# A change to a kernel

A Trainium2 kernel in raw Bass. Each change is traced through the code before it is run; then its result is given, and at the end why.

## The inputs

The reference program's inputs, by name, type and shape:

~~~text
x: float32 [32, 32, 512]
ctx_1024: float32 [32, 257, 512]
mask_BxS2_bf0: bool [32, 257]
L0_xattn_Wq: float32 [512, 1024]
L0_xattn_bq: float32 [1024]
L0_xattn_Wk: float32 [512, 1024]
L0_xattn_bk: float32 [1024]
L0_xattn_Wv: float32 [512, 1024]
L0_xattn_bv: float32 [1024]
L0_xattn_Wo: float32 [1024, 512]
L0_xattn_bo: float32 [512]
L0_attn_w_qkv: float32 [3072, 512]
L0_attn_w_gate: float32 [1024, 512]
L0_attn_w_out: float32 [512, 1024]
L0_ffn_gate_w: float32 [64, 512]
L0_ffn_w_gate: float32 [64, 384, 512]
L0_ffn_w_up: float32 [64, 384, 512]
L0_ffn_w_down: float32 [64, 512, 384]
L1_xattn_Wq: float32 [1024, 512]
L1_xattn_bq: float32 [1024]
L1_xattn_Wk: float32 [1024, 512]
L1_xattn_bk: float32 [1024]
L1_xattn_Wv: float32 [1024, 512]
L1_xattn_bv: float32 [1024]
L1_xattn_Wo: float32 [512, 1024]
L1_xattn_bo: float32 [512]
L1_attn_Wq: float32 [512, 512]
L1_attn_Wk: float32 [512, 512]
L1_attn_Wv: float32 [512, 512]
L1_attn_Wo: float32 [512, 512]
L1_ffn_W_experts: float32 [8, 512, 512]
L1_ffn_b_experts: float32 [8, 512]
L1_ffn_W_router: float32 [8, 512]
L1_ffn_b_router: float32 [8]
~~~

## The kernel

This version passes the check below. Parts that the changes do not touch are left out, as marked.

~~~python
from contextlib import ExitStack, contextmanager
import concourse.bass as bass
from concourse import mybir
F32 = mybir.dt.float32
BF16 = mybir.dt.bfloat16
I32 = mybir.dt.int32
U32 = mybir.dt.uint32
U8 = mybir.dt.uint8
ALU = mybir.AluOpType
ACT = mybir.ActivationFunctionType
AX = mybir.AxisListType
P = 128
B, S, D = 32, 32, 512
TILES = B * S // P
SEQS = P // S
KD = D // P
NCTX = 257
TAIL = NCTX - S
H = 16
DH = 64
HD = H * DH
BANK = 512
EXPERTS, TOPK, CAP, INTER = 64, 8, 128, 384
EXPERTS1, TOPK1 = 8, 2
SLOTS = 4
ROUND = 8
EW = KD * INTER * 2 + INTER // P * D
MASKED = -1e30
APART = -3e38
EPS = 1e-5
INFO = 6
NOWHERE = 4096
UNSEEN = 1024
class Count:
    def __init__(self):
        self.n, self.i, self.per = 0, None, 0
    def add(self, k=1):
        self.n += k
    def value(self, back=0):
        n = self.n - back
        return n if self.i is None else self.i * self.per + n
@contextmanager
def rounds(eng, n, per):
    starts = [c.n for c, _ in per]
    with eng.Fori(0, n) as i:
        for c, k in per:
            c.i, c.per = i, k
        yield i
    for (c, k), start in zip(per, starts):
        assert c.n == start + k, (c.n - start, k)
        c.i, c.per, c.n = None, 0, start + k * n
def wait(eng, sem, value):
    if not isinstance(value, int) or value > 0:
        eng.wait_ge(sem, value)
class Counts:
    def __init__(self):
        self.xn, self.proj, self.tp, self.p, self.sm = Count(), Count(), Count(), Count(), Count()
        self.s, self.o, self.rest, self.ctxh = Count(), Count(), Count(), Count()
        self.gate, self.sel, self.wmat, self.route = Count(), Count(), Count(), Count()
        self.tail = [Count(), Count()]
        self.ctxT, self.ctxr, self.vlast = [Count(), Count()], [Count(), Count()], Count()
class Attention:
    def __init__(self, name, dh, loads, cross=False, gated=False, rope=False):
        self.name, self.dh, self.loads = name, dh, loads
        self.cross, self.gated, self.rope = cross, gated, rope
# ... lines 66 to 73 left out
        self.places = [c * self.rows + r for r in range(self.rows) for c in range(H // self.rows)]
        self.order = [0, 2, 1, 3] if self.rows == 2 else [0, 1, 2, 3]
        self.per_proj = self.parts + len(self.early) + len(self.late) + 1
        self.per_tp = 4 + 2 * self.halves + 2
def build(nc, t):
    with ExitStack() as ctx:
        def sb(name, words, dt=F32):
            return ctx.enter_context(nc.sbuf_tensor(name, [P, words], dt))[:, :]
        def sem(name):
            return ctx.enter_context(nc.semaphore(name))
        def carve(buf, base, *sizes):
            for n in sizes:
                assert base + n <= buf.shape[1], (base, n)
                yield buf[:, base:base + n]
                base += n
# ... lines 89 to 91 left out
        small = sb("small", 1240)
        ident = sb("ident", P)
        psum = ctx.enter_context(nc.psum_tensor("psum", [P, 8 * BANK], F32))[:, :]
        bank = [psum[:, n * BANK:(n + 1) * BANK] for n in range(8)]
        PROJ, SCORE, TP = 0, 2, 6
        W = KD * HD
        wq0, wk0, wv0, wo0 = carve(arena, 0, W, W, W, W)
        wgate0, wout0 = carve(arena, 0, W, W)
        wqkv0, bq0, bk0, bv0, bo0 = carve(arena, 17408, 3 * W, HD, HD, HD, D)
        slots = list(carve(arena, 2 * W, *[EW] * SLOTS))
        wk1, wv1, qp, ut = carve(arena, 0, W, W, KD * H * P, KD * H * P)
        wo1, wq1, bo1 = carve(arena, 24576, W, W, D)
        W1 = KD * D
        rope, alibi = carve(arena, 0, 4 * D, H * P)
        awv1, awo1, awq1, awk1 = carve(arena, 24576, W1, W1, W1, W1)
        (wexp1,) = carve(arena, 2 * W, EXPERTS1 * W1)
        xn, xnT = carve(work, 0, D, D)
        (ctxh, q, k, v, gate, qT, kT, s, pT, tail0, tail1, rest) = carve(
            work, 2 * D, D, HD, HD, HD, HD, HD, HD, H * P, H * P, KD * TAIL, KD * TAIL, D)
        tail = [tail0, tail1]
        o, oT = s[:, 0:HD], pT[:, 0:HD]
        vrest = gate
        router0, iota64, tokens, tri, ones = carve(arena, 32768, KD * EXPERTS, EXPERTS, TILES * 3, P // 2, P // 2)
        (logit, prob, sel, ranked, chosen, wsel, wrest, eq, selb, cumb, posm, slotinfo, iota128,
         onehot0, onehot1, xg0, xg1, xgT0, xgT1, gtanh, hid0, hid1, y0, y1,
         stats_all, mv_all, var_all, half_all, root_all, step_all) = carve(
            work, 2 * D, EXPERTS, EXPERTS, EXPERTS, TOPK, TOPK, EXPERTS, EXPERTS, TOPK * EXPERTS,
            EXPERTS // 2, EXPERTS // 2, TILES * EXPERTS, TILES * EXPERTS * INFO // 2, CAP,
            TILES * CAP // 2, TILES * CAP // 2, D, D, D, D, INTER, INTER, INTER, D, D,
            6 * TILES, 2 * TILES, TILES, TILES, TILES, TILES)
        chosen_u = chosen.bitcast(U32)
        selb, cumb, slotinfo, tri, ones = (b.bitcast(BF16) for b in (selb, cumb, slotinfo, tri, ones))
        onehot, xg, xgT = [onehot0.bitcast(BF16), onehot1.bitcast(BF16)], [xg0, xg1], [xgT0, xgT1]
        hid, y = [hid0, hid1], [y0, y1]
        (q1, qT1, o1, p1, pT1, ctxT0, ctxr0, ctxT1, ctxr1, vlast, bq1, bk1, bv1) = carve(
            work, 2 * D, HD, HD, HD, SEQS * NCTX, 2 * SEQS * P, *[KD * NCTX, 2 * D] * 2, HD, HD, HD, HD)
        ctxT, ctxr = [ctxT0, ctxT1], [ctxr0, ctxr1]
        oT1, qk = qT1, o1
        ctx_last = p1[:, 0:KD * B]
        router1, wmat, wT, bexp, brouter, iota8, logit1, prob1, pick, ranked1, chosen1 = carve(
            work, 2 * D, KD * EXPERTS1, P, P, D, *[EXPERTS1] * 7)
        def some(n, at=[0]):
            at[0] += n
            assert at[0] <= 1240, at
            return small[:, at[0] - n:at[0]]
        stats, mv, var, half, root, step = some(6), some(2), some(1), some(1), some(1), some(1)
        negmax, total, inv, restp = some(H), some(H), some(H), some(H)
        blockmask, causal, apart = some(P), some(P), some(P)
        keymask = some(TILES * S)
        keymask_u8 = some(TILES * S // 4)
        csum = some(KD * SEQS)
        top, rsum, rinv = some(1), some(1), some(1)
        gidx, sidx, wslot = carve(keymask_u8, 2 * H, ROUND, ROUND, ROUND)
        fidx, empty, zero, held = some(1), some(1), some(1), some(1)
        ctok, crow, negc = some(H), some(H), some(SEQS)
        ends = restp[:, 0:2 * SEQS]
        tok_ends = keymask_u8[:, 0:2 * H]
        xn_d = nc.dram_tensor("xn_rows", (B * S, D), F32, kind="Internal").ap()
        x_d = nc.dram_tensor("x_rows", (B * S, D), F32, kind="Internal").ap()
        vlast_d = nc.dram_tensor("last_values", (B, HD), F32, kind="Internal").ap()
# ... lines 152 to 154 left out
                                         "k1", "v1", "q1", "o1", "ctx_last", "bias_q1", "bias1", "bo1", "rope", "alibi", "aq1", "ak1", "av1", "ao1",
                                         "tables1", "experts1")}
        s_ctxh, s_tail_used = sem("ctx_head_loaded"), sem("ctx_tail_summed")
        s_tail = [sem("ctx_tail_even_loaded"), sem("ctx_tail_odd_loaded")]
        s_rest = sem("ctx_rest_ready")
        s_ready = sem("small_tables_ready")
        s_xn = sem("xn_ready")
        s_proj, s_proj_free = sem("projection_full"), sem("projection_taken")
        s_tp, s_tp_free = sem("transposed_full"), sem("transposed_taken")
        s_s, s_sm, s_p = sem("scores_full"), sem("scores_masked"), sem("probs_ready")
        s_o, s_o_ready = sem("output_full"), sem("output_ready")
        s_gate, s_gate_tanh = sem("gate_ready"), sem("gate_tanh_ready")
        s_end = {n: sem("finished_" + n) for n in ("xattn0", "attn0", "moe0", "xattn1", "attn1")}
        s_out = sem("stored")
        s_xn_d, s_x_d, s_x_back = sem("xn_rows_written"), sem("x_rows_written"), [sem("x_tile0_back"), sem("x_back")]
        s_logit, s_exp, s_sel = sem("logits_ready"), sem("routing_exp_ready"), sem("choice_ready")
        s_ew = [sem(f"expert_weights_{j}") for j in range(SLOTS)]
        s_onehot, s_idx, s_slot = sem("onehot_ready"), sem("slots_full"), sem("slots_ready")
        s_gather = [sem("gathered_even"), sem("gathered_odd")]
        s_xgt, s_xgt_free = sem("slots_turned"), sem("slots_turned_taken")
        s_g, s_gu, s_gtanh, s_h = sem("gate_full"), sem("up_full"), sem("expert_tanh_ready"), sem("hidden_ready")
        s_y, s_y_ready = sem("down_full"), sem("down_ready")
        s_scatter = sem("scattered")
        s_ctxT = [sem("ctx_columns_even"), sem("ctx_columns_odd")]
        s_ctxr = [sem("ctx_rows_even"), sem("ctx_rows_odd")]
        s_vlast_d, s_vlast = sem("last_values_written"), sem("last_values_loaded")
        s_held = sem("held")
        s_wmat, s_final = sem("expert_shares_ready"), sem("tile_final")
        xattn0 = Attention("xattn0", DH, {"q": "q0", "k": "k0", "v": "v0", "out": "o0"}, cross=True)
        attn0 = Attention("attn0", DH, {"q": "qkv0", "gate": "gate0", "out": "out0"}, gated=True)
        attn1 = Attention("attn1", D // H, {"q": "aq1", "k": "ak1", "v": "av1", "out": "ao1"}, rope=True)
        weights = {(attn1, "q"): awq1, (attn1, "k"): awk1, (attn1, "v"): awv1, (attn1, "out"): awo1, (xattn0, "q"): wq0, (xattn0, "k"): wk0, (xattn0, "v"): wv0, (xattn0, "rest"): wv0,
                   (xattn0, "out"): wo0, (attn0, "gate"): wgate0, (attn0, "out"): wout0}
        for n, which in enumerate("qkv"):
            weights[attn0, which] = wqkv0[:, n * W:(n + 1) * W]
        def moving(st, which, half_):
            w = weights[st, which].rearrange("p (k n) -> p k n", k=KD)
            return w[:, :, half_ * BANK:(half_ + 1) * BANK]
        block = ctx.enter_context(nc.Block())
        ROUTE_PROJ, CROSS_PROJ = 4, 3 + H
        CROSS_TILE = CROSS_PROJ + SEQS * 4 + 3
        def pe_project(pe, c, emit, banks=2):
            wait(pe, s_proj_free, c.proj.value(banks - 1))
            emit(bank[PROJ + c.proj.n % banks]).then_inc(s_proj, 1)
            c.proj.add()
        def pe_transpose(pe, c, pieces):
            wait(pe, s_tp_free, c.tp.value(1))
            to = bank[TP + c.tp.n % 2]
            for j, src in enumerate(pieces):
                done = nc.tensor.transpose(to[:, j * P:(j + 1) * P], src, ident[:, :])
            done.then_inc(s_tp, 1)
            c.tp.add()
        def pe_turn_xn(pe, c, parts, banks=2):
            c.xn.add()
            wait(pe, s_xn, c.xn.value())
            n = KD // parts
            for part in range(parts):
                def emit(to):
                    for j in range(n):
                        at = (part * n + j) * P
                        done = nc.tensor.transpose(to[:, j * P:(j + 1) * P], xn[:, at:at + P], ident[:, :])
                    return done
                pe_project(pe, c, emit, banks)
        def attention_pe(pe, st, c):
            def projections(blocks, first=False):
                for which, half_ in blocks:
                    if first and half_ == 0 and which in st.loads:
                        pe.wait_ge(s_w[st.loads[which]], 16)
                    src = xnT
                    if st.cross and which in "kv":
                        src = ctxh
                    if st.cross and which == "k" and half_ == 0:
                        c.ctxh.add(16)
                        wait(pe, s_ctxh, c.ctxh.value())
                    if which == "rest":
                        src = rest
                        if half_ == 0:
                            c.rest.add()
                            wait(pe, s_rest, c.rest.value())
                    w = moving(st, which, half_)
                    def emit(to):
                        for j in range(KD):
                            done = nc.tensor.matmul(to, src[:, j * P:(j + 1) * P], w[:, j, :],
                                                    start=(j == 0), stop=(j == KD - 1))
                        return done
                    pe_project(pe, c, emit)
            def turn_probs():
                for g in st.order:
                    c.p.add()
                    wait(pe, s_p, c.p.value())
                    pe_transpose(pe, c, [s[:, (4 * g + j) * P:(4 * g + j + 1) * P] for j in range(4)])
            def first_half(first=False):
                pe_turn_xn(pe, c, st.parts)
                if not first:
                    turn_probs()
                wait(pe, s_proj_free, c.proj.value())
                projections(st.early, first)
            def turn_qk():
                wait(pe, s_proj_free, c.proj.value(len(st.late)))
                for src in (q, k):
                    for half_ in range(st.halves):
                        pe_transpose(pe, c, [src[:, (half_ * 4 + j) * P:(half_ * 4 + j + 1) * P] for j in range(4)])
                return c.tp.value()
            def scores(turned):
                wait(pe, s_tp_free, turned)
                for h in range(H):
                    ch, off = divmod(h * st.dh, P)
                    n = st.places.index(h)
                    done = nc.tensor.matmul(bank[SCORE + n // 4][:, n % 4 * P:(n % 4 + 1) * P],
                                            qT[off:off + st.dh, ch * P:(ch + 1) * P],
                                            kT[off:off + st.dh, ch * P:(ch + 1) * P], start=True, stop=True)
                    if n % 4 == 3:
                        done.then_inc(s_s, 1)
            def values():
                for m, g in enumerate(st.order):
                    wait(pe, s_tp_free, c.tp.value(3 - m))
                    for n in range(4 * g, 4 * g + 4):
                        at = st.places[n] * st.dh
                        done = nc.tensor.matmul(bank[SCORE + at // BANK][:, at % BANK:at % BANK + st.dh],
                                                pT[:, n * P:(n + 1) * P], v[:, at:at + st.dh], start=True, stop=True)
                done.then_inc(s_o, 1)
            def turn_out():
                c.o.add()
                wait(pe, s_o_ready, c.o.value())
                n = st.chunks // 2
                for part in range(2):
                    pe_transpose(pe, c, [o[:, (part * n + j) * P:(part * n + j + 1) * P] for j in range(n)])
            def project_out():
                wait(pe, s_tp_free, c.tp.value())
                w = weights[st, "out"].rearrange("p (k n) -> p k n", k=st.chunks)
                def emit(to):
                    for j in range(st.chunks):
                        done = nc.tensor.matmul(to, oT[:, j * P:(j + 1) * P], w[:, j, :],
                                                start=(j == 0), stop=(j == st.chunks - 1))
                    return done
                pe_project(pe, c, emit)
# ... lines 291 to 310 left out
        def route_pe(pe, c):
            def tile():
                pe_turn_xn(pe, c, 2)
                wait(pe, s_proj_free, c.proj.value())
                def logits(to):
                    for j in range(KD):
                        done = nc.tensor.matmul(to[:, 0:EXPERTS], xnT[:, j * P:(j + 1) * P],
                                                router0[:, j * EXPERTS:(j + 1) * EXPERTS], start=(j == 0), stop=(j == KD - 1))
                    return done
                def positions(to):
                    nc.tensor.matmul(to[:, 0:EXPERTS], tri, selb, start=True, stop=False)
                    return nc.tensor.matmul(to[:, 0:EXPERTS], ones, cumb, start=False, stop=True)
                pe_project(pe, c, logits)
                c.sel.add()
                wait(pe, s_sel, c.sel.value())
                pe_project(pe, c, positions)
            pe.wait_ge(s_w["tables0"], 16 * TABLES0)
            tile()
            with rounds(pe, TILES - 1, [(c.xn, 1), (c.proj, ROUTE_PROJ), (c.sel, 1)]):
                tile()
        def experts_pe(pe, c):
            def slots_of(e, r):
                wait(pe, s_onehot, ROUND * r + e + 1)
                wait(pe, s_slot, ROUND * r + e)
                info = slotinfo.rearrange("p (t e n) -> p t e n", t=TILES, e=EXPERTS)
                for j in range(TILES):
                    at = ROUND * r + e
                    if isinstance(at, int):
                        rhs = info[:, j, at, :]
                    else:
                        rhs = slotinfo[:, bass.ds(at * INFO + j * EXPERTS * INFO, INFO)]
                    done = nc.tensor.matmul(bank[7][:, 0:INFO], onehot[e % 2][:, j * CAP:(j + 1) * CAP], rhs,
                                            start=(j == 0), stop=(j == TILES - 1))
                done.then_inc(s_idx, 1)
            def turn(e, r):
                wait(pe, s_gather[e % 2], 64 * r + 16 * (e // 2) + 16)
                wait(pe, s_xgt_free, ROUND * r + e)
                for j in range(KD):
                    done = nc.tensor.transpose(bank[4][:, j * P:(j + 1) * P], xg[e % 2][:, j * P:(j + 1) * P], ident)
                done.then_inc(s_xgt, 1)
            def gate_up(e, r):
                wait(pe, s_ew[e % SLOTS], 32 * r + 16 * (e // SLOTS) + 16)
                wait(pe, s_xgt_free, ROUND * r + e + 1)
                for m in range(2):
                    w = slots[e % SLOTS][:, m * KD * INTER:(m + 1) * KD * INTER]
                    to = bank[e % 2 * 2 + m]
                    for n in range(INTER // P):
                        for j in range(KD):
                            at = j * INTER + n * P
                            done = nc.tensor.matmul(to[:, n * P:(n + 1) * P], w[:, at:at + P],
                                                    xgT[e % 2][:, j * P:(j + 1) * P], start=(j == 0), stop=(j == KD - 1))
                    done.then_inc([s_g, s_gu][m], 1)
            def down(e, r):
                wait(pe, s_h, ROUND * r + e + 1)
                w = slots[e % SLOTS][:, 2 * KD * INTER:]
                for j in range(INTER // P):
                    done = nc.tensor.matmul(bank[5 + e % 2], hid[e % 2][:, j * P:(j + 1) * P], w[:, j * D:(j + 1) * D],
                                            start=(j == 0), stop=(j == INTER // P - 1))
                done.then_inc(s_y, 1)
            for e in range(4):
                slots_of(e, 0)
            turn(0, 0)
            gate_up(0, 0)
            turn(1, 0)
            def eight(r, final):
                for e in range(ROUND):
                    if not (final and e >= ROUND - 1):
                        gate_up(e + 1, r)
                    if not (final and e >= ROUND - 2):
                        turn(e + 2, r)
                    if not (final and e >= ROUND - 4):
                        slots_of(e + 4, r)
                    down(e, r)
            with pe.Fori(0, EXPERTS // ROUND - 1) as r:
                eight(r, False)
            eight(EXPERTS // ROUND - 1, True)
        def cross_pe(pe, c):
            qpv = qp.rearrange("p (c b n) -> p c b n", c=KD, b=SEQS)
            utv = ut.rearrange("p (c h n) -> p c h n", c=KD, h=H)
            def project_q(behind):
                wait(pe, s_proj_free, c.proj.value(behind))
                w = wq1.rearrange("p (k n) -> p k n", k=KD)
                for half_ in range(2):
                    def emit(to):
                        for j in range(KD):
                            done = nc.tensor.matmul(to, xnT[:, j * P:(j + 1) * P], w[:, j, half_ * BANK:(half_ + 1) * BANK],
                                                    start=(j == 0), stop=(j == KD - 1))
                        return done
                    pe_project(pe, c, emit)
            def turn_q():
                for half_ in range(2):
                    wait(pe, s_proj_free, c.proj.value(1 - half_))
                    pe_transpose(pe, c, [q1[:, (half_ * 4 + j) * P:(half_ * 4 + j + 1) * P] for j in range(4)])
            def queries_wk():
                for h in range(H):
                    if h % 8 == 0:
                        wait(pe, s_tp_free, c.tp.value(1 - h // 8))
                    pair, off = h // 2, h % 2 * DH
                    def emit(to):
                        for j in range(KD):
                            at = pair * D + j * P
                            done = nc.tensor.matmul(to[:, j * P:(j + 1) * P], wk1[off:off + DH, at:at + P],
                                                    qT1[off:off + DH, pair * P:(pair + 1) * P], start=True, stop=True)
                        return done
                    pe_project(pe, c, emit)
            def last_values():
                w = wv1.rearrange("p (k n) -> p k n", k=KD)
                for half_ in range(2):
                    def emit(to):
                        for j in range(KD):
                            done = nc.tensor.matmul(to[0:B, :], ctx_last[:, j * B:(j + 1) * B],
                                                    w[:, j, half_ * BANK:(half_ + 1) * BANK], start=(j == 0), stop=(j == KD - 1))
                        return done
                    pe_project(pe, c, emit)
            def scores(b):
                c.ctxT[b % 2].add(16)
                wait(pe, s_ctxT[b % 2], c.ctxT[b % 2].value())
                for rt in range(4):
                    for j in range(KD):
                        done = nc.tensor.matmul(bank[SCORE + rt][:, 0:NCTX], qpv[:, j, b, rt * P:(rt + 1) * P],
                                                ctxT[b % 2][:, j * NCTX:(j + 1) * NCTX], start=(j == 0), stop=(j == KD - 1))
                    done.then_inc(s_s, 1)
            def turn_weights():
                c.p.add(4)
                wait(pe, s_p, c.p.value())
                for kc in range(2):
                    pe_transpose(pe, c, [p1[:, rt * NCTX + kc * P:rt * NCTX + (kc + 1) * P] for rt in range(4)])
            def mix(b):
                c.ctxr[b % 2].add(16)
                wait(pe, s_ctxr[b % 2], c.ctxr[b % 2].value())
                wait(pe, s_tp_free, c.tp.value())
                for j in range(KD):
                    def emit(to):
                        for kc in range(2):
                            at = kc * D + j * P
                            done = nc.tensor.matmul(to, ctxr[b % 2][:, at:at + P], pT1[:, kc * 4 * P:(kc + 1) * 4 * P],
                                                    start=(kc == 0), stop=(kc == 1))
                        return done
                    pe_project(pe, c, emit)
            def out_heads(half_):
                w = wv1.rearrange("p (k n) -> p k n", k=KD)
                def emit(to):
                    for h in range(half_ * 8, half_ * 8 + 8):
                        for j in range(KD):
                            done = nc.tensor.matmul(to[:, h % 8 * DH:(h % 8 + 1) * DH], utv[:, j, h, :],
                                                    w[:, j, h * DH:(h + 1) * DH], start=(j == 0), stop=(j == KD - 1))
                    return done
                pe_project(pe, c, emit)
            def turn_out():
                for half_ in range(2):
                    wait(pe, s_proj_free, c.proj.value(1 - half_))
                    pe_transpose(pe, c, [o1[:, (half_ * 4 + j) * P:(half_ * 4 + j + 1) * P] for j in range(4)])
            def project_out():
                w = wo1.rearrange("p (k n) -> p k n", k=HD // P)
                def emit(to):
                    for j in range(HD // P):
                        if j % 4 == 0:
                            wait(pe, s_tp_free, c.tp.value(1 - j // 4))
                        done = nc.tensor.matmul(to, oT1[:, j * P:(j + 1) * P], w[:, j, :],
                                                start=(j == 0), stop=(j == HD // P - 1))
                    return done
                pe_project(pe, c, emit)
            def tile(final):
                for b in range(SEQS - 1):
                    turn_weights()
# ... lines 476 to 481 left out
                if not final:
                    project_q(KD)
                    turn_q()
                    queries_wk()
                wait(pe, s_proj_free, c.proj.value(0 if final else 2 + H))
                out_heads(0)
                if not final:
# ... lines 489 to 515 left out
                def product(w, n):
                    def emit(to):
                        for j in range(KD):
                            done = nc.tensor.matmul(to[:, 0:n], xnT[:, j * P:(j + 1) * P], w[:, j * n:(j + 1) * n],
                                                    start=(j == 0), stop=(j == KD - 1))
                        return done
                    pe_project(pe, c, emit, 4)
# ... lines 523 to 551 left out
        def layernorm(dve, i):
            xt = x[:, bass.ds(i * D, D)]
            dve.drain()
            nc.vector.bn_stats(stats, xt)
            dve.drain()
            nc.vector.bn_aggr(mv, stats)
            dve.drain()
            nc.vector.tensor_scalar(var, mv[:, 1:2], EPS, None, ALU.add)
            dve.drain()
            inverse_roots(dve, var, half, root, step)
            nc.vector.tensor_scalar(xn, xt, mv[:, 0:1], root, ALU.subtract, ALU.mult).then_inc(s_xn, 1)
        def statistics(dve):
            dve.drain()
            for j in range(1, TILES):
                nc.vector.bn_stats(stats_all[:, 6 * j:6 * j + 6], x[:, j * D:(j + 1) * D])
            dve.drain()
            for j in range(1, TILES):
                nc.vector.bn_aggr(mv_all[:, 2 * j:2 * j + 2], stats_all[:, 6 * j:6 * j + 6])
            dve.drain()
            nc.vector.tensor_scalar(var_all[:, 1:], mv_all[:, 3::2], EPS, None, ALU.add)
            dve.drain()
            inverse_roots(dve, var_all[:, 1:], half_all[:, 1:], root_all[:, 1:], step_all[:, 1:])
        def dve_take(dve, c, op, banks=2):
            c.proj.add()
            wait(dve, s_proj, c.proj.value())
            op(bank[PROJ + (c.proj.n - 1) % banks]).then_inc(s_proj_free, 1)
        def dve_take_xn(dve, c, parts, banks=2):
            n = D // parts
            for part in range(parts):
                dve_take(dve, c, lambda src: nc.vector.tensor_copy(xnT[:, part * n:(part + 1) * n], src[:, 0:n]), banks)
        def heads(st, ap):
            return ap.rearrange("p (r c) -> p c r", r=st.rows).unsqueeze(3).broadcast_to(
                [P, H // st.rows, st.rows, st.dh])
        def by_head(st, ap):
            return ap.rearrange("p (c r n) -> p c r n", r=st.rows, n=st.dh)
# ... lines 587 to 621 left out
            def sum_tail(b):
                c.tail[b % 2].add(16)
                wait(dve, s_tail[b % 2], c.tail[b % 2].value())
                nc.vector.tensor_reduce(csum[:, b:KD * SEQS:SEQS], tail[b % 2].rearrange("p (k n) -> p k n", k=KD),
                                        AX.X, ALU.add).then_inc(s_tail_used, 1)
                if b == SEQS - 1:
                    dve.drain()
                    nc.vector.tensor_copy(rest.rearrange("p (c n) -> p c n", n=S),
                                          csum.unsqueeze(2).broadcast_to([P, KD * SEQS, S])).then_inc(s_rest, 1)
            def take_early():
                take(st.early, sum_tail if st.cross else lambda n: None)
# ... lines 633 to 686 left out
            def add_to_x(i):
                xt = x[:, bass.ds(i * D, D)]
                dve_take(dve, c, lambda src: nc.vector.tensor_tensor(xt, xt, src, ALU.add))
                if st.cross:
                    dve.drain()
                    nc.vector.tensor_tensor(xt, xt, bo0, ALU.add)
# ... lines 693 to 728 left out
            def normalise(i):
                xt = x[:, bass.ds(i * D, D)]
                wait(dve, s_xn_d, i * 16)
                nc.vector.tensor_scalar(xn, xt, mv_all[:, bass.ds(i * 2, 1)], root_all[:, bass.ds(i, 1)],
                                        ALU.subtract, ALU.mult).then_inc(s_xn, 1)
# ... lines 734 to 783 left out
        def experts_dve(dve, c):
            posv = posm.rearrange("p (t e) -> p t e", t=TILES)
            def ask(e, r):
                wait(dve, s_idx, ROUND * r + e - 1)
                at = ROUND * r + e
                if isinstance(at, int):
                    place = posv[:, :, at:at + 1]
                else:
                    place = posm[:, bass.ds(at, (TILES - 1) * EXPERTS + 1)][:, 0::EXPERTS].unsqueeze(2)
                nc.vector.tensor_tensor(onehot[e % 2].rearrange("p (t n) -> p t n", t=TILES),
                                        iota128.unsqueeze(1).broadcast_to([P, TILES, CAP]),
                                        place.broadcast_to([P, TILES, CAP]), ALU.is_equal).then_inc(s_onehot, 1)
            def answer(e, r):
                n = e % ROUND
# ... lines 798 to 810 left out
            def silu_up(e, r):
                wait(dve, s_gtanh, ROUND * r + e + 1)
                nc.vector.scalar_tensor_tensor(gtanh, gtanh, 1.0, bank[e % 2 * 2][:, 0:INTER], ALU.add, ALU.mult)
                dve.drain()
                wait(dve, s_gu, ROUND * r + e + 1)
                nc.vector.scalar_tensor_tensor(hid[e % 2], gtanh, 0.5, bank[e % 2 * 2 + 1][:, 0:INTER],
                                               ALU.mult, ALU.mult).then_inc(s_h, 1)
            def take_down(e, r):
                wait(dve, s_scatter, 128 * r + 16 * (e - 2) + 16)
                wait(dve, s_y, ROUND * r + e + 1)
                nc.vector.tensor_scalar(y[e % 2], bank[5 + e % 2], wslot[:, e % ROUND:e % ROUND + 1], None,
                                        ALU.mult).then_inc(s_y_ready, 1)
            dve.wait_ge(s_w["iota128"], 16)
            for e in range(4):
                ask(e, 0)
                answer(e, 0)
            def eight(r, final):
                for e in range(ROUND):
                    silu_up(e, r)
                    if not (final and e >= ROUND - 4):
                        ask(e + 4, r)
                        answer(e + 4, r)
                    take_down(e, r)
# ... lines 834 to 837 left out
        def cross_dve(dve, c):
            qpv = qp.rearrange("p (c b h n) -> p c b h n", c=KD, b=SEQS, h=H)
            utv = ut.rearrange("p (c h b n) -> p c h b n", c=KD, h=H, b=SEQS)
            def take_q():
                for half_ in range(2):
                    part = slice(half_ * BANK, (half_ + 1) * BANK)
                    dve_take(dve, c, lambda src: nc.vector.scalar_tensor_tensor(
                        q1[:, part], src, DH ** -0.5, bq1[:, part], ALU.mult, ALU.add))
            def keys_bias():
                dve.drain()
                nc.vector.tensor_tensor(qk, q1, bk1, ALU.mult)
                dve.drain()
                nc.vector.tensor_reduce(ctok, qk.rearrange("p (h n) -> p h n", h=H), AX.X, ALU.add)
                dve.drain()
                for b in range(SEQS):
                    for n in range(4):
                        nc.vector.tensor_copy(crow[n * S:(n + 1) * S, b * 4:b * 4 + 4], ctok[b * S:(b + 1) * S, n::4])
            def take_queries():
                for h in range(H):
                    dve_take(dve, c, lambda src: nc.vector.tensor_copy(
                        qpv[:, :, :, h, :], src.rearrange("p (c b n) -> p c b n", c=KD, b=SEQS)))
            def maxima(b):
                for rt in range(4):
                    c.s.add()
                    wait(dve, s_s, c.s.value())
                    nc.vector.tensor_reduce(negmax[:, rt:rt + 1], bank[SCORE + rt][:, 0:NCTX], AX.X, ALU.max, negate=True)
                dve.drain()
                cb = crow[:, b * 4:b * 4 + 4]
                nc.vector.tensor_tensor(negc, negmax[:, 0:4], cb, ALU.subtract)
                dve.drain()
                nc.vector.tensor_tensor(negc, negc, cb, ALU.add).then_inc(s_sm, 1)
            def move_ends(b):
                c.p.add(4)
                wait(dve, s_p, c.p.value())
                nc.vector.tensor_copy(ends[:, SEQS:], p1.rearrange("p (r n) -> p r n", r=4)[:, :, NCTX - 1])
                dve.drain()
                for n in range(4):
                    nc.vector.tensor_copy(tok_ends[b * S:(b + 1) * S, n * 8:n * 8 + 8], ends[n * S:(n + 1) * S, :])
            def take_mix(b):
                for j in range(KD):
                    dve_take(dve, c, lambda src: nc.vector.tensor_copy(
                        utv[:, j, :, b, :], src.rearrange("p (h n) -> p h n", h=H)))
# ... lines 880 to 893 left out
            def take_heads(half_):
                part = slice(half_ * BANK, (half_ + 1) * BANK)
                weight = inv[:, half_ * 8:half_ * 8 + 8].unsqueeze(2).broadcast_to([P, 8, DH])
                def op(src):
                    nc.vector.tensor_tensor(o1[:, part].rearrange("p (h n) -> p h n", h=8),
                                            src.rearrange("p (h n) -> p h n", h=8), weight, ALU.mult)
                    dve.drain()
                    return nc.vector.tensor_tensor(o1[:, part], o1[:, part], vlast[:, part], ALU.add)
                dve_take(dve, c, op)
            def add_to_x(i):
                xt = x[:, bass.ds(i * D, D)]
                dve_take(dve, c, lambda src: nc.vector.tensor_tensor(xt, xt, src, ALU.add))
                dve.drain()
                nc.vector.tensor_tensor(xt, xt, bo1, ALU.add)
            def tile(i, final):
                for b in range(SEQS - 1):
                    move_ends(b)
# ... lines 911 to 988 left out
        def act_take(act, c, to):
            c.tp.add()
            wait(act, s_tp, c.tp.value())
            src = bank[TP + (c.tp.n - 1) % 2]
            nc.scalar.copy(to, src[:, 0:to.free_size()]).then_inc(s_tp_free, 1)
        def attention_act(act, st, c):
            def take_qk():
                for to in (qT, kT):
                    for half_ in range(st.halves):
                        act_take(act, c, to[:, half_ * BANK:(half_ + 1) * BANK])
            def exps():
# ... lines 1000 to 1003 left out
                for m, g in enumerate(st.order):
                    c.sm.add()
                    wait(act, s_sm, c.sm.value())
                    if m == 3 and st.cross:
                        nc.scalar.activation(restp, restp, ACT.Exp)
                    for n in range(4 * g, 4 * g + 4):
# ... lines 1010 to 1013 left out
            def take_probs():
                for g in st.order:
                    act_take(act, c, pT[:, 4 * g * P:4 * (g + 1) * P])
            def take_out():
                n = st.width // 2
                for part in range(2):
                    act_take(act, c, oT[:, part * n:(part + 1) * n])
# ... lines 1021 to 1026 left out
                take_probs()
                take_qk()
                take_out()
                exps()
            take_probs()
            take_out()
        def route_act(act, c):
            with rounds(act, TILES, [(c.route, 1)]) as i:
                act.wait_ge(s_xn, i + 2 * TILES + 1)
                act.dma_start(xn_d[bass.ds(i * P, P), :], xn).then_inc(s_xn_d, 16)
                c.route.add()
                wait(act, s_logit, c.route.value())
                nc.scalar.activation(prob, logit, ACT.Exp, bias=top, accum_out=rsum).then_inc(s_exp, 1)
        def experts_act(act, c):
            def turned(e, r):
                wait(act, s_xgt, ROUND * r + e + 1)
                nc.scalar.copy(xgT[e % 2], bank[4]).then_inc(s_xgt_free, 1)
            def tanh(e, r):
                wait(act, s_h, ROUND * r + e)
                wait(act, s_g, ROUND * r + e + 1)
                nc.scalar.activation(gtanh, bank[e % 2 * 2][:, 0:INTER], ACT.Tanh, scale=0.5).then_inc(s_gtanh, 1)
            turned(0, 0)
            tanh(0, 0)
            turned(1, 0)
            def eight(r, final):
                for e in range(ROUND):
                    if not (final and e >= ROUND - 1):
                        tanh(e + 1, r)
                    if not (final and e >= ROUND - 2):
                        turned(e + 2, r)
            with act.Fori(0, EXPERTS // ROUND - 1) as r:
                eight(r, False)
            eight(EXPERTS // ROUND - 1, True)
        def cross_act(act, c):
            def turned(to):
                for half_ in range(2):
                    act_take(act, c, to[:, half_ * BANK:(half_ + 1) * BANK])
            def exps():
                c.sm.add()
                wait(act, s_sm, c.sm.value())
                for rt in range(4):
                    nc.scalar.activation(p1[:, rt * NCTX:(rt + 1) * NCTX], bank[SCORE + rt][:, 0:NCTX], ACT.Exp,
                                         bias=negc[:, rt:rt + 1], accum_out=ends[:, rt:rt + 1]).then_inc(s_p, 1)
            def tile(final):
                for b in range(SEQS - 1):
                    turned(pT1)
                    exps()
                turned(pT1)
                if not final:
                    turned(qT1)
                if not final:
                    exps()
                turned(oT1)
            turned(qT1)
            exps()
            with rounds(act, TILES - 1, [(c.tp, 4 + 2 * SEQS), (c.sm, SEQS)]):
                tile(False)
            tile(True)
        def moe1_act(act, c):
            def tile():
                c.route.add()
                wait(act, s_logit, c.route.value())
                nc.scalar.activation(prob1, logit1, ACT.Exp, bias=top, accum_out=rsum).then_inc(s_exp, 1)
                act_take(act, c, wT)
            with rounds(act, TILES // 2, [(c.tp, 2), (c.route, 2)]):
                tile()
                tile()
        TABLES0, TABLES1 = 5, 4
        @block.tensor
        def _(pe):
            c = Counts()
            pe.wait_ge(s_ident, 16)
            attention_pe(pe, xattn0, c)
            attention_pe(pe, attn0, c)
            route_pe(pe, c)
            experts_pe(pe, c)
            cross_pe(pe, c)
            attention_pe(pe, attn1, c)
            moe1_pe(pe, c)
        @block.vector
        def _(dve):
            c = Counts()
            dve.wait_ge(s_x0, 16)
            layernorm(dve, 0)
            attention_dve(dve, xattn0, c)
            attention_dve(dve, attn0, c)
            route_dve(dve, c)
            experts_dve(dve, c)
            cross_dve(dve, c)
            attention_dve(dve, attn1, c)
            moe1_dve(dve, c)
        @block.scalar
        def _(act):
            c = Counts()
            attention_act(act, xattn0, c)
            attention_act(act, attn0, c)
            route_act(act, c)
            experts_act(act, c)
            cross_act(act, c)
            attention_act(act, attn1, c)
            moe1_act(act, c)
        @block.gpsimd
        def _(pool):
            def load(to, name, k, s_):
                pool.dma_start(to.rearrange("p (k n) -> p k n", k=k),
                               t[name].rearrange("(k p) n -> p k n", p=P)).then_inc(s_, 16)
# ... lines 1133 to 1143 left out
            def hold():
                wait(pool, s_held, holds.value())
                nc.gpsimd.tensor_tensor(held, zero, zero, ALU.add).then_inc(s_held, 1)
                holds.add()
            def gather(e, r):
                pool.wait_ge(s_slot, ROUND * r + e + 1)
                wait(pool, s_xgt, ROUND * r + e - 1)
                hold()
                pool.indirect_dma_start(xg[e % 2], None, xn_d, bass.IndirectOffsetOnAxis(
                    ap=gidx.bitcast(U32)[:, e % ROUND:e % ROUND + 1], axis=0)).then_inc(s_gather[e % 2], 16)
            def scatter(e, r):
                pool.wait_ge(s_y_ready, ROUND * r + e + 1)
                wait(pool, s_scatter, 128 * r + 16 * e)
                hold()
                pool.indirect_dma_start(x_d, bass.IndirectOffsetOnAxis(
                    ap=sidx.bitcast(U32)[:, e % ROUND:e % ROUND + 1], axis=0), y[e % 2], None,
                    bounds_check=B * S - 1, oob_is_err=False, compute_op=ALU.add).then_inc(s_scatter, 16)
            def eight(r, final):
                for e in range(ROUND):
                    if not (final and e >= ROUND - 3):
                        gather(e + 3, r)
                    scatter(e, r)
# ... lines 1166 to 1174 left out
        def _(sp):
            def load(to, name, k, s_):
                sp.dma_start(to.rearrange("p (k n) -> p k n", k=k),
                             t[name].rearrange("(k p) n -> p k n", p=P)).then_inc(s_, 16)
            def load_row(to, name, s_):
                sp.dma_start(to, t[name].partition_broadcast(P)).then_inc(s_, 16)
            def load_head(i):
                sp.dma_start(ctxh, t["ctx_head"][bass.ds(i * P, P), :]).then_inc(s_ctxh, 16)
            def load_tail(b, i):
                sp.dma_start(tail[b % 2], t["ctx_tail"][bass.ds((i * SEQS + b) * P, P), :]).then_inc(s_tail[b % 2], 16)
            sp.dma_start(x[:, 0:D], t["x"][0:P, :]).then_inc(s_x0, 16)
            sp.dma_start(ident, t["ident"]).then_inc(s_ident, 16)
            load(wq0, "q0", KD, s_w["q0"])
            load_row(bq0, "bq0", s_w["bias_qk0"])
# ... lines 1189 to 1205 left out
            V_READ = xattn0.parts + len(xattn0.early) + xattn0.halves
            def load_tile(i, projected):
                for b in range(SEQS):
                    if b == 2:
                        sp.wait_ge(s_proj, projected)
                        load_head(i)
                    sp.wait_ge(s_tail_used, i * SEQS + b - 1)
                    load_tail(b, i)
# ... lines 1214 to 1224 left out
            for j in range(SLOTS):
                if j == 2:
                    sp.wait_ge(s_end["attn0"], 1)
                sp.dma_start(slots[j], t["experts0"][j * P:(j + 1) * P, :]).then_inc(s_ew[j], 16)
            with sp.Fori(1, EXPERTS // SLOTS) as r:
                for j in range(SLOTS):
                    sp.wait_ge(s_y, r * 4 - 3 + j)
                    sp.dma_start(slots[j], t["experts0"][bass.ds((r * SLOTS + j) * P, P), :]).then_inc(s_ew[j], 16)
            sp.wait_ge(s_scatter, 16 * EXPERTS)
            sp.dma_start(x[:, 0:D], x_d[0:P, :]).then_inc(s_x_back[0], 16)
# ... lines 1235 to 1238 left out
            def load_columns(b, seq):
                sp.dma_start(ctxT[b % 2], t["ctxT"][bass.ds(seq * P, P), :]).then_inc(s_ctxT[b % 2], 16)
            def load_rows(b, seq):
                sp.dma_start(ctxr[b % 2].rearrange("p (c d) -> p c d", c=2),
                             t["ctx"][bass.ds(seq, 1), 0:2 * P, :].rearrange("o (c p) d -> (o p) c d", p=P)).then_inc(s_ctxr[b % 2], 16)
            def load_last(i):
                sp.dma_start(vlast, vlast_d[bass.ds(i * SEQS, SEQS), :].unsqueeze(1).broadcast_to([SEQS, S, HD])).then_inc(s_vlast, 16)
# ... lines 1246 to 1248 left out
            def load_ctx(b, i):
                if isinstance(i, int) and b < 2:
                    load_columns(b, i * SEQS + b)
                    load_rows(b, i * SEQS + b)
                    return
                sp.wait_ge(s_s, (i * SEQS + b - 1) * 4 + before_s)
                load_columns(b, i * SEQS + b)
                sp.wait_ge(s_proj, i * CROSS_TILE + before + mixed[b - 2] if b >= 2
                           else (i - 1) * CROSS_TILE + before + mixed[b + 2])
                load_rows(b, i * SEQS + b)
# ... lines 1259 to 1296 left out
def kernel(**inputs):
# ... lines 1298 to 1302 left out
    def transposed(w):
        return np.ascontiguousarray(np.swapaxes(w, -1, -2))
# ... lines 1305 to 1323 left out
    def by_partition(w):
        n, rows, cols = w.shape
        return w.reshape(n, rows // P, P, cols).transpose(0, 2, 1, 3).reshape(n * P, rows // P * cols)
# ... lines 1327 to 1329 left out
    cos, sin = (np.tile(np.repeat(f(freqs), 2, axis=-1), (1, H)).astype(np.float32) for f in (np.cos, np.sin))
    sin = sin * np.tile(np.array([-1, 1], np.float32), D // 2)
# ... lines 1332 to 1336 left out
    arrays.update({
        "experts0": np.concatenate([by_partition(transposed(a["L0_ffn_" + n])) for n in ("w_gate", "w_up", "w_down")], axis=1),
        "router0": transposed(a["L0_ffn_gate_w"]),
        "iota64": np.tile(np.arange(EXPERTS, dtype=np.float32), (P, 1)),
        "iota128": np.tile(np.arange(CAP, dtype=np.float32), (P, 1)),
# ... lines 1342 to 1359 left out
    t = {n[3:]: nc.dram_tensor(n, w.shape, mybir.dt.from_np(w.dtype), kind="ExternalInput").ap()
         for n, w in arrays.items()}
    t["out"] = nc.dram_tensor("out", (B * S, D), F32, kind="ExternalOutput").ap()
# ... lines 1363 to 1366 left out
~~~

## The check

Each version is built for the chip and then run in the instruction-level simulator with its race detector on. The run must end, and the outputs must be finite and agree with the reference within bounds. A version can fail by a data race, a semaphore race, a deadlock, NaN or inf, wrong values, a read of memory that it has not written, or a refusal by the build. The simulator fills memory that was never written with NaN and refuses most reads of bytes that still belong to an earlier tile.

## Change 1, to the kernel above

~~~diff
--- before.py
+++ after.py
@@ -113,16 +113,16 @@
         vrest = gate
         router0, iota64, tokens, tri, ones = carve(arena, 32768, KD * EXPERTS, EXPERTS, TILES * 3, P // 2, P // 2)
         (logit, prob, sel, ranked, chosen, wsel, wrest, eq, selb, cumb, posm, slotinfo, iota128,
-         onehot0, onehot1, xg0, xg1, xgT0, xgT1, gtanh, hid0, hid1, y0, y1,
+         onehot0, onehot1, xg0, xg1, xgT0, xgT1, gtanh, hid0, hid1, hidT0, hidT1, y0, y1,
          stats_all, mv_all, var_all, half_all, root_all, step_all) = carve(
             work, 2 * D, EXPERTS, EXPERTS, EXPERTS, TOPK, TOPK, EXPERTS, EXPERTS, TOPK * EXPERTS,
             EXPERTS // 2, EXPERTS // 2, TILES * EXPERTS, TILES * EXPERTS * INFO // 2, CAP,
-            TILES * CAP // 2, TILES * CAP // 2, D, D, D, D, INTER, INTER, INTER, D, D,
+            TILES * CAP // 2, TILES * CAP // 2, D, D, D, D, INTER, INTER, INTER, INTER, INTER, D, D,
             6 * TILES, 2 * TILES, TILES, TILES, TILES, TILES)
         chosen_u = chosen.bitcast(U32)
         selb, cumb, slotinfo, tri, ones = (b.bitcast(BF16) for b in (selb, cumb, slotinfo, tri, ones))
         onehot, xg, xgT = [onehot0.bitcast(BF16), onehot1.bitcast(BF16)], [xg0, xg1], [xgT0, xgT1]
-        hid, y = [hid0, hid1], [y0, y1]
+        hid, hidT, y = [hid0, hid1], [hidT0, hidT1], [y0, y1]
         (q1, qT1, o1, p1, pT1, ctxT0, ctxr0, ctxT1, ctxr1, vlast, bq1, bk1, bv1) = carve(
             work, 2 * D, HD, HD, HD, SEQS * NCTX, 2 * SEQS * P, *[KD * NCTX, 2 * D] * 2, HD, HD, HD, HD)
         ctxT, ctxr = [ctxT0, ctxT1], [ctxr0, ctxr1]
@@ -173,6 +173,7 @@
         s_gather = [sem("gathered_even"), sem("gathered_odd")]
         s_xgt, s_xgt_free = sem("slots_turned"), sem("slots_turned_taken")
         s_g, s_gu, s_gtanh, s_h = sem("gate_full"), sem("up_full"), sem("expert_tanh_ready"), sem("hidden_ready")
+        s_ht, s_ht_free = sem("hidden_turned"), sem("hidden_turned_taken")
         s_y, s_y_ready = sem("down_full"), sem("down_ready")
         s_scatter = sem("scattered")
         s_ctxT = [sem("ctx_columns_even"), sem("ctx_columns_odd")]
@@ -348,34 +349,41 @@
                 for j in range(KD):
                     done = nc.tensor.transpose(bank[4][:, j * P:(j + 1) * P], xg[e % 2][:, j * P:(j + 1) * P], ident)
                 done.then_inc(s_xgt, 1)
-            def gate_up(e, r):
-                wait(pe, s_ew[e % SLOTS], 32 * r + 16 * (e // SLOTS) + 16)
-                wait(pe, s_xgt_free, ROUND * r + e + 1)
-                for m in range(2):
-                    w = slots[e % SLOTS][:, m * KD * INTER:(m + 1) * KD * INTER]
-                    to = bank[e % 2 * 2 + m]
-                    for n in range(INTER // P):
-                        for j in range(KD):
-                            at = j * INTER + n * P
-                            done = nc.tensor.matmul(to[:, n * P:(n + 1) * P], w[:, at:at + P],
-                                                    xgT[e % 2][:, j * P:(j + 1) * P], start=(j == 0), stop=(j == KD - 1))
-                    done.then_inc([s_g, s_gu][m], 1)
+            def gate_up(e, r, which):
+                if which == 0:
+                    wait(pe, s_ew[e % SLOTS], 32 * r + 16 * (e // SLOTS) + 16)
+                    wait(pe, s_xgt_free, ROUND * r + e + 1)
+                w = slots[e % SLOTS][:, which * KD * INTER:(which + 1) * KD * INTER]
+                for j in range(KD):
+                    done = nc.tensor.matmul(bank[e % 2 * 2 + which][:, 0:INTER], xgT[e % 2][:, j * P:(j + 1) * P],
+                                            w[:, j * INTER:(j + 1) * INTER], start=(j == 0), stop=(j == KD - 1))
+                done.then_inc([s_g, s_gu][which], 1)
+            def turn_hidden(e, r):
+                wait(pe, s_h, ROUND * r + e + 1)
+                wait(pe, s_ht_free, ROUND * r + e)
+                for j in range(INTER // P):
+                    done = nc.tensor.transpose(bank[7][:, P + j * P:P + (j + 1) * P], hid[e % 2][:, j * P:(j + 1) * P], ident)
+                done.then_inc(s_ht, 1)
             def down(e, r):
-                wait(pe, s_h, ROUND * r + e + 1)
+                wait(pe, s_ht_free, ROUND * r + e + 1)
                 w = slots[e % SLOTS][:, 2 * KD * INTER:]
                 for j in range(INTER // P):
-                    done = nc.tensor.matmul(bank[5 + e % 2], hid[e % 2][:, j * P:(j + 1) * P], w[:, j * D:(j + 1) * D],
+                    done = nc.tensor.matmul(bank[5 + e % 2], hidT[e % 2][:, j * P:(j + 1) * P], w[:, j * D:(j + 1) * D],
                                             start=(j == 0), stop=(j == INTER // P - 1))
                 done.then_inc(s_y, 1)
             for e in range(4):
                 slots_of(e, 0)
             turn(0, 0)
-            gate_up(0, 0)
+            gate_up(0, 0, 0)
+            gate_up(0, 0, 1)
             turn(1, 0)
             def eight(r, final):
                 for e in range(ROUND):
                     if not (final and e >= ROUND - 1):
-                        gate_up(e + 1, r)
+                        gate_up(e + 1, r, 0)
+                    turn_hidden(e, r)
+                    if not (final and e >= ROUND - 1):
+                        gate_up(e + 1, r, 1)
                     if not (final and e >= ROUND - 2):
                         turn(e + 2, r)
                     if not (final and e >= ROUND - 4):
@@ -1045,6 +1053,9 @@
                 wait(act, s_h, ROUND * r + e)
                 wait(act, s_g, ROUND * r + e + 1)
                 nc.scalar.activation(gtanh, bank[e % 2 * 2][:, 0:INTER], ACT.Tanh, scale=0.5).then_inc(s_gtanh, 1)
+            def take_hidden(e, r):
+                wait(act, s_ht, ROUND * r + e + 1)
+                nc.scalar.copy(hidT[e % 2], bank[7][:, P:P + INTER]).then_inc(s_ht_free, 1)
             turned(0, 0)
             tanh(0, 0)
             turned(1, 0)
@@ -1052,6 +1063,7 @@
                 for e in range(ROUND):
                     if not (final and e >= ROUND - 1):
                         tanh(e + 1, r)
+                    take_hidden(e, r)
                     if not (final and e >= ROUND - 2):
                         turned(e + 2, r)
             with act.Fori(0, EXPERTS // ROUND - 1) as r:
~~~

### Trace

1. Hunks, in diff order.
 - The carve of `work` gains `hidT0, hidT1` (INTER = 384 words each) after `hid1`. This moves `y0, y1` and the `stats_all`…`step_all` group up by 768 words. The `hidT` list is added.
 - New semaphores `s_ht`, `s_ht_free`.
 - PE: `gate_up(e, r, which)` does one matrix per call, with xgT stationary, weights moving, into `bank[e % 2 * 2 + which][:, 0:INTER]`.
 - PE: `turn_hidden` transposes hid into `bank[7][:, 128:512]`. `down` waits on `s_ht_free` and reads hidT.
 - PE order: gate(e+1), turn_hidden(e), up(e+1), turn(e+2), slots_of(e+4), down(e).
 - ACT: `take_hidden(e)` copies bank 7 columns 128:512 into hidT, between `tanh(e+1)` and `turned(e+2)`.

2. Do the new sizes fit? Offsets relative to 2*D are: logit to chosen 208, wsel/wrest 336, eq 848, selb/cumb 912, posm 1424, slotinfo 2960, iota128 3088, onehots 4112, xg/xgT 6160, gtanh 6544, hid 7312, hidT 8080, y 9104, statistics 9200. The cross carve of the same buffer reaches 3072 + 1028 + 1024 + 2*2052 + 4096 = 13324. The size of `work` is in left-out lines, but the passing code already carves past 9200. No refusal.

3. Do the moved names overlap live data from attn0? There, s is 6656..8704 and pT is 8704..10752, so the statistics group moves from s into 9104..9200, inside `oT = pT[:, 0:HD]`. `statistics` reads x tiles 1 to 7, so the values need tile 7's `add_to_x`. That waits for `s_proj` from `project_out`, whose last matmul follows every read of oT. The call site is left out. On the printed lines, the data it needs puts it after those reads.

4. Do they overlap cross's early loads? y now lies at 8080..9104, over ctxT1 (7176..8204) and ctxr1 (8204..9228). hidT lies in ctxT1. SP has `sp.wait_ge(s_scatter, 16 * EXPERTS)` before the printed cross loaders. All 64 scatters imply every y was read and every `down` done. The next buffer, vlast, begins at 9228, beyond 9200. Some loads nearby are left out, but nothing printed reaches the moved bytes early.

5. Is the new product right? Block j of the weight is w[:, j*384:(j+1)*384], input rows j*128.. by hidden columns. xgT block j is [input, slot]. Out is [slot, 384], summed over j = 0..3 with start only at j = 0: one group in its bank, 384 columns, at most 512. Transposing three 128-column blocks gives [hidden, slot], exactly the stationary operand that `down` had before. The elementwise steps are layout-blind. The values agree.

6. Does the new order deadlock? For e = 0: PE has issued gate(0) and up(0), then issues gate(1), and waits s_h >= 1. DVE `silu_up(0)` needs s_gtanh 1 (ACT `tanh(0)`, s_g 1) and s_gu 1, both available. `tanh(1)` needs s_h 1 and s_g 2, and gate(1) is ahead of turn_hidden(0). `take_hidden(0)` needs s_ht 1; `turned(2)` follows and needs s_xgt 3, from turn(2), which needs s_xgt_free 2 from the earlier turned(1). down(0) needs s_ht_free 1.
 For e = 3, r = 2: turn_hidden waits s_h >= 20 and s_ht_free >= 19, the latter met because down(2) already waited for 19. At e = 7 of r = 7: turn_hidden(7) waits s_h 64, down waits s_ht_free 64; `take_hidden(7)` is unguarded by `final`, so the count arrives. No cycle.

7. Buffer reuse once the old wait in `down` is gone. gate_up(e+1) rewrites banks last read by silu_up(e-1); turn_hidden(e-1) waited for s_h = e before it. silu_up(e+2) rewrites hid[e%2]; it follows tanh(e+2), which waits s_g e+3, from gate(e+2), issued after turn_hidden(e). take_hidden(e+2) rewrites hidT[e%2] on s_ht e+3, after down(e). The Trainium skill's TensorE page says matmuls start and complete in program order, so these later increments cover the earlier reads.

8. Bank 7 now has two tenants. Does the clearing of written bits spoil either? The group of eight in `slots_of` is issued without a transpose between, and a start clears bits, not data, as the Trainium skill's PSUM page states. hid transposes already in the bank keep their values. Values are safe in that respect.

9. Who orders `slots_of(e+4)`, writing bank 7 columns 0:6, against ACT's `take_hidden(e)`, reading columns 128:512? Take e = 0, r = 0. PE issues turn_hidden(0), s_ht = 1; ACT may then start its copy. PE goes on:
 - up(1) has no wait, since `which == 1`.
 - turn(2) waits for gather(2) and `s_xgt_free >= 2`. That is turned(1), issued by ACT before tanh(1) and take_hidden(0).
 - slots_of(4) waits `s_onehot >= 5` and `s_slot >= 4`. The fifth onehot comes from DVE `ask(4)`, which follows silu_up(0) and itself waits only on s_idx >= 3.
 - s_slot 4 comes from an answer before the loop.
 The only wait on s_ht_free >= 1 in this trip is in down(0), after slots_of(4).

10. Could an indirect chain close it? silu_up(0) rests on tanh(0), before take_hidden(0). gather(2) rests on s_slot 3 and s_xgt 1. For a middle trip, r = 2, e = 3 (expert 19): slots_of waits s_onehot 24 and s_slot 23; DVE reached ask(23) after take_down(18), which rests on down(18) and so on s_ht_free 19, the previous expert's copy. s_ht_free 20 is required by nobody before the write. The elapsed time of up(e+1) and turn(e+2) makes overlap less likely but orders nothing.

11. Does it matter with disjoint columns? Both use partitions 0..127 of one 2 KiB bank, so every quadrant is shared. The PSUM page of the Trainium skill says a TensorE write and a ScalarE read in one bank and quadrant collide, disjoint columns included, and must be guarded by bank.

12. A second pair: DVE's answer(e+4) follows s_idx e+5, and in the original the slot result sits in bank 7. Its lines are partly left out. If it reads there, that read is also unordered with take_hidden(e). In the other direction, turn_hidden(e+1) waits s_h e+2 from silu_up(e+1), issued by DVE after answer(e+4). That narrows the fault to ACT's copy.

13. Weighing: layout, counts, reuse and space close. What remains is the bank 7 pair of steps 9 to 11, in each trip that issues slots_of. It involves no shared bytes, so numbers would stay right unless the accesses meet. The expected failure is a reported PSUM bank conflict between PE and ACT. The doubt is whether the detector judges this pair by ordering or only by overlap in time.

Verdict before the run: it fails with a data race (chance of passing: 27 in 100).

### Result

The version failed with a data race.

~~~text
PsumBankConflict: PSUM bank conflict (core 0): Activation READ(psum) and the earlier PE WRITE(psum) both use PSUM bank 7, partitions 0-31, and nothing orders them: the earlier instruction is PE instruction #2006 and engine Activation is only synchronized with PE instructions through #1991.
Prior Instruction I-984 :  PE Matmult out=[dt.float32@psum_set+3584:[[4096, 128], [1, 6]]] in=[dt.bfloat16@work_set:R[PE_tmp_982][[28928, 128], [1, 6]], dt.bfloat16@work_set+8992:[[28928, 128], [1, 128]]] start_tensor_calc=False stop_tensor_calc=False tile_size=(128, 128) tile_position=(0, 0) 
Current Instruction I-5913 : ACT TensorCopy wait:S[hidden_turned]>=R[Activation_tmp_5905] out=[dt.float32@work_set+8336:[[14464, 128], [1, 384]]] in=[dt.float32@psum_set+3712:[[4096, 128], [1, 384]]]  update:S[hidden_turned_taken]++1
~~~

## Trying a fix

Step 9 found it: the PE Matmult at `psum_set+3584` is `slots_of` writing bank 7; the Activation read at `psum_set+3712`, 384 wide, is `take_hidden`. PE #2006 lies beyond #1991. `slots_of` must wait for the preceding `take_hidden`, whose count `s_ht_free` already carries.

~~~diff
--- before.py
+++ after.py
@@ -334,4 +334,5 @@
                 wait(pe, s_onehot, ROUND * r + e + 1)
                 wait(pe, s_slot, ROUND * r + e)
+                wait(pe, s_ht_free, ROUND * r + e - 3)
                 info = slotinfo.rearrange("p (t e n) -> p t e n", t=TILES, e=EXPERTS)
                 for j in range(TILES):
~~~

`slots_of(e + 4)` now waits for count e + 1, so `take_hidden(e)` has read bank 7 first; the answer that follows `s_idx` is ordered too. The four opening calls give at most 0 and skip the wait. ACT reaches `take_hidden(e)` from gate(e + 1) and `turn_hidden(e)`, both issued earlier, so no cycle appears. `down` already needs the same count. The remaining risk is a conflict hidden in left-out lines around the moved buffers. Chance of passing: 88 in 100.

The patched version passed the check.

The run confirms that one wait in `slots_of` removes the reported conflict and brings no deadlock; the patched version was not run on a chip. The patch cures the fault. It gives up the overlap of `take_hidden(e)` with `slots_of(e + 4)` and keeps all of change 1. "The answer that follows `s_idx` is ordered too" rests on left-out lines of `answer`: its read of bank 7 is likely, not printed. The printed lines show no other place to mend.

## Why change 1 failed

The deciding rule comes from the message and the Trainium skill's PSUM page: two engines' accesses to one bank and quadrant must be ordered, disjoint columns included. A chip would be harmed whenever the accesses overlap in time: `PSUM_COLLISION` and mostly wrong reads (not run). Before change 1, `experts_act` has no access to bank 7; on the printed lines ACT reads that bank only through `act_take`, in the other phases.

The trace in hindsight. The forecast was right. Steps 9 to 11 decided it and hold. The carve totals recount: 9200, 13324, and y at 8080..9104; step 10's counts 24, 23, 19 and 20 hold.

The message settles step 13's doubt: the detector reports the pair because nothing orders it. Step 9's "answer before the loop" and step 12's possible DVE read in `answer` rest on left-out lines; no run shows that second pair. In the patched version `slots_of(e + 4)` waits for the copy of `take_hidden(e)`, so a DVE read that waits for that call's `s_idx` would come after the copy as well.

To carry over. When a change places a new tile in unused columns of a PSUM bank already in use, list each engine's accesses to that whole bank, and find for each cross-engine pair that shares a quadrant, two reads included, the wait that orders one access before the other.
